# Transformer layer with sink self-attention, cross-attention and quantised feed-forward

A Trainium2 kernel in raw Bass, and a series of changes to it. Each change is traced through the code, then its result is given.

The kernel runs `NG` = 8 trips of four sequences each, and every engine has its own `Fori` loop over the trips. The tensor engine fills four PSUM slots of two banks each, and the scalar and vector engines read them out, splitting values into high and low float16 parts. Per slot, `full` counts tiles filled and `free`, from a start of 1, counts tiles read out; `claim`, `filled` and `drained` turn a tile's place in its slot into a count to wait for. The sync engine loads inputs, passes the rotated queries and keys through DRAM scratch and stores the results. The GpSimd engine adds rotary terms and does part of the rounding, and a vector-engine semaphore, `v_self`, orders that engine's own dependent steps.

## The inputs

The reference program's inputs, by name, type and shape:

~~~text
x: float32 [32, 100, 256]
ctx_512: float32 [32, 1444, 64]
L0_attn_qkv_w: float32 [3072, 256]
L0_attn_qkv_b: float32 [3072]
L0_attn_out_w: float32 [256, 2048]
L0_attn_out_b: float32 [256]
L0_attn_sinks: float32 [32]
L0_xattn_Wq: float32 [256, 256]
L0_xattn_Wkv_expand: float32 [512, 64]
L0_xattn_Wout: float32 [256, 256]
L0_ffn_w_gate: float32 [704, 256]
L0_ffn_w_up: float32 [704, 256]
L0_ffn_w_down: float32 [256, 704]
L0_ffn_up_reorder_index: int32 [256]
L0_ffn_down_reorder_index: int32 [704]
~~~

## The kernel

This version passes the check below. Parts that the changes do not touch are left out, as marked.

~~~python
from contextlib import ExitStack
import math
import numpy as np
import concourse.bass as bass
from concourse import mybir
F32, F16, BF16, I32 = mybir.dt.float32, mybir.dt.float16, mybir.dt.bfloat16, mybir.dt.int32
ALU, ACT, AX = mybir.AluOpType, mybir.ActivationFunctionType, mybir.AxisListType
P = 128
B, T, D = 32, 100, 256
G = 4
NG = B // G
N = G * T
CD = D // P
NH, NKV, HD = 32, 8, 64
QUADS = (NH + NKV) // 4
XH, XD, L = 16, 16, 64
F = 704
FC = -(-F // P)
FL = F - (FC - 1) * P
FH = F // 2
W = 96
XS = XD + 1
XVW = (XH - 1) * XS + W
WS = 64.0
EPS = 1e-5
FP8_MAX = 448.0
SUB = 1.5 * 2.0 ** 14
NEG = -1e30
SLOTS = 4
KINDS = {"a": (NH, 1.0 / math.sqrt(HD)), "c": (XH, 1.0 / math.sqrt(XD))}
# ... lines 31 to 46 left out
def ffn_tiles():
    out = []
    for b in range(G):
        out += [("f", "qT", b, 0), ("f", "G", b, 0), ("f", "U", b, 0)]
        if b:
            out += [("f", "tT", b - 1, 0), ("f", "D", b - 1, 0)]
    return out + [("f", "tT", G - 1, 0), ("f", "D", G - 1, 0)]
QUAD_ORDER = [8, 9] + list(range(8))
Q_Y = [1, 2, 4, 6]
Q_T = [3, 5, 7, 8]
PREP_V0 = 2 + FC + CD + 4
PREP_N = [11] * (2 * FC) + [12] * CD
VBASE = [PREP_V0 + sum(PREP_N[:n]) for n in range(len(PREP_N))]
PREP_VALL = PREP_V0 + sum(PREP_N)
def group_tiles():
    out = [("xT", 1)]
    out += [("qk", u) for u in QUAD_ORDER]
    out += [("v", b) for b in range(G)]
    out += attention_tiles("a")
    out += [("xT", 2), ("ctxT",), ("xq",), ("xk",)]
    out += [("xv", b) for b in range(G)]
    out += attention_tiles("c")
    out += ffn_tiles()
    return out
HI_TILES = [t for t in group_tiles() if t[0] in ("xT", "ctxT", "xq", "xk") or t[1:2] == ("OT",)]
V_STEPS = 3 * 8 + 2 * 2 * G + (2 * NH // 8 + XH // 8) * G + (G + 4) + G * (1 + 4 + 1)
CONST_ALL = 16 * 14
def build(nc, io):
# ... lines 75 to 78 left out
    with ExitStack() as ctx:
        def sb(name, shape, dt):
            return ctx.enter_context(nc.sbuf_tensor(name, shape, dt))
        def sem(name):
            return ctx.enter_context(nc.semaphore(name))
        slot = [ctx.enter_context(nc.psum_tensor(f"slot{s}", [P, 2, 512], F32)) for s in range(SLOTS)]
# ... lines 85 to 98 left out
        sinT = sb("sinT", [P, N], F32)
        bqk = sb("bqk", [P, 2 * QUADS], F32)
        bv_bc = sb("bv_bc", [T, 512], F32)
        bo_bc = sb("bo_bc", [T, D], F32)
# ... lines 103 to 108 left out
        MB = [sb(f"maskT_m{i}", [T + 3, NH * T], BF16) for i in range(2)]
        X = sb("X", [T, G, D], F32)
        XN = sb("XN", [T, G, D], F32)
        OUT = sb("OUT", [T, G, D], F32)
        xT = [sb(f"xT_{k}", [P, CD, N], F16) for k in ("hi", "lo")]
        ROT = sb("rope_terms", [P, 2 * 4 * N], F32)
        SUM = sb("rope_sums", [P, 2 * 2 * N], F32)
        R = [sb(f"split{i}", [P, 4, N], F16) for i in range(2)]
        QA = [sb(f"QA{i}", [P, NH * 2 * T], F16) for i in range(2)]
        KA = [sb(f"KA{i}", [P, NKV, 2 * T], F16) for i in range(2)]
        KB = [sb(f"KB{i}", [P, NKV, 2 * T], F16) for i in range(2)]
        V = sb("V", [T, G, NKV, W], F32)
        PR = sb("probs", [T, 2 * 8 * T], F32)
        ON = sb("attn_out", [T, NH * HD], F32)
        OT = [sb(f"attn_outT_{k}", [P, 16, T], F16) for k in ("hi", "lo")]
        C0 = sb("ctx_rows", [T, G, L], F32)
        CT = sb("ctxT", [P, N], F16)
        XV = sb("XV", [T, G, XVW], F32)
        qT = sb("qT", [P, CD, T], F16)
        tT = sb("tT", [P, FC, T], F16)
        stats = sb("stats", [T, G, 6], F32)
        mv = sb("mv", [T, G, 2], F32)
        ve = sb("var_eps", [T, G], F32)
        rstd = sb("rstd", [T, G], F32)
        mx = [sb(f"row_max{i}", [T, NH], F32) for i in range(2)]
        sm = [sb(f"sink_shift{i}", [T, NH], F32) for i in range(2)]
        es = [sb(f"sink_exp{i}", [T, NH], F32) for i in range(2)]
        MR = [sb(f"neg_max{i}", [NH, 3, T], BF16) for i in range(2)]
        mr_rest = sb("mr_rest", [NH, T], F32)
        den = sb("den", [T, 2, 8], F32)
        rden = sb("rden", [T, 2, 8], F32)
        ry = sb("ry", [T, G], F32)
        rry = sb("rry", [T, G], F32)
        ky = sb("ky", [T, G], F32)
        kMy = sb("kMy", [T, G], F32)
        sx = sb("sx", [T, G], F32)
        rt = sb("rt", [T, G], F32)
        rrt = sb("rrt", [T, G], F32)
        kt = sb("kt", [T, G], F32)
        kMt = sb("kMt", [T, G], F32)
# ... lines 149 to 152 left out
        XQ = QA[0][:].rearrange("p (h n) -> p h n", h=XH)
        XK = QA[1][:].rearrange("p (h n) -> p h n", h=XH)
# ... lines 155 to 185 left out
        wdown_ld = sem("wdown_ld")
        full = [sem(f"slot_full{s}") for s in range(SLOTS)]
        free = [sem(f"slot_free{s}") for s in range(SLOTS)]
        x_ld, c_ld, out_st = sem("x_ld"), sem("ctx_ld"), sem("out_st")
        ln_var, ln_rstd, xn_rdy = sem("ln_var"), sem("ln_rstd"), sem("xn_rdy")
        hi_rdy = sem("hi_rdy")
        rope_sum, rope_hi, rope_lo = sem("rope_sum"), sem("rope_hi"), sem("rope_lo")
        sc_w = [sem(f"scratch_write{i}") for i in range(2)]
        xsc_w = sem("x_scratch_write")
        qa_ld = [sem(f"qa_ld{i}") for i in range(2)]
        xqk_ld = sem("xqk_ld")
        xk_zero = sem("xk_zero")
        s_done = sem("self_scores_done")
        mr_rdy = sem("mr_rdy")
        mb_ld = [sem(f"mb_ld{i}") for i in range(2)]
        sm_rdy, es_rdy = sem("sm_rdy"), sem("es_rdy")
        xb_rdy = sem("xb_rdy")
        yk_rdy, tk_rdy = sem("yk_rdy"), sem("tk_rdy")
        abs_rdy, qs_rdy, q_rdy = sem("abs_rdy"), sem("qs_rdy"), sem("q_rdy")
        g_rdy, th_rdy, w_rdy, t_rdy = sem("g_rdy"), sem("th_rdy"), sem("w_rdy"), sem("t_rdy")
        out_rdy = sem("out_rdy")
        stood = sem("stood")
        v_self = sem("dve_step")
        def claim(it, *t):
            return free[slot_of[t]], it, uses[slot_of[t]], use_of[t] + 1
        def filled(it, *t):
            return full[slot_of[t]], it, uses[slot_of[t]], use_of[t] + 1
        def drained(it, *t):
            return free[slot_of[t]], it, uses[slot_of[t]], use_of[t] + 2
        def wait(eng, *positions):
            for i, (s, it, per_group, k) in enumerate(positions):
                if not any(s is s2 and (k2, j) > (k, i) for j, (s2, _, _, k2) in enumerate(positions) if j != i):
                    eng.wait_ge(s, it * per_group + k)
        def tile(*t):
            return slot[slot_of[t]]
        def full_sem(*t):
            return full[slot_of[t]]
        def free_sem(*t):
            return free[slot_of[t]]
        def stand(eng):
            eng.sem_inc(stood, 1)
        consts = [(cosT[:], io["cosT"]), (sinT[:], io["sinT"]), (bqk[:], io["bqk"]), (bv_bc[:], io["bv"]),
                  (bo_bc[:], io["bo"]), (sink_bc[:], io["sinks"]), (id32[:], io["id32"]),
# ... lines 229 to 239 left out
        NS = len(splits)
        wrows = [(m, c, P if c < FC - 1 else FL, D) for m in ("g", "u") for c in range(FC)]
        wrows += [("d", c, P, F) for c in range(CD)]
        sc = io["scratch"]
# ... lines 244 to 246 left out
        def _(sp):
# ... lines 248 to 260 left out
            def load_self(it, p):
                for k in range(4):
                    src = sc[it, 0:8, :, k, 2 * T * p:2 * T * (p + 1)].rearrange("u (h f) t -> f (u h) t", h=4)
                    sp.dma_start(qa[p][32 * k:32 * k + 32], src).then_inc(qa_ld[p], 16)
                for row, k, dst in ((0, 0, KA), (32, 1, KA), (64, 0, KA), (96, 1, KA), (0, 2, KB), (32, 3, KB)):
                    src = sc[it, 8:10, :, k, 2 * T * p:2 * T * (p + 1)].rearrange("u (h f) t -> f (u h) t", h=4)
                    sp.dma_start(dst[p][row:row + 32], src).then_inc(qa_ld[p], 16)
            def load_neg_max(it, kind, b):
                h = KINDS[kind][0]
                sp.wait_ge(mr_rdy, it * 2 * G + ((kind == "c") * G + b + 1))
                stand(sp)
                for k in range(3):
                    sp.dma_start(MB[b % 2][T + k:T + k + 1, 0:h * T], MR[b % 2][0:h, k, :]).then_inc(mb_ld[b % 2], 16)
            with sp.Fori(0, NG) as it:
                sp.dma_start(X[:], io["x"][it].rearrange("b t d -> t b d")).then_inc(x_ld, 16)
                sp.dma_start(C0[:], io["ctx"][it].rearrange("b t d -> t b d")).then_inc(c_ld, 16)
                for n, u in enumerate(QUAD_ORDER):
                    sp.wait_ge(rope_lo, it * QUADS + (n + 1))
                    stand(sp)
                    sp.dma_start(sc[it, u], R[n % 2][:]).then_inc(sc_w[n % 2], 16)
                for i in range(2):
                    sp.wait_ge(sc_w[i], it * (16 * QUADS // 2) + 16 * QUADS // 2)
                    stand(sp)
                for p in range(2):
                    load_self(it, p)
                for b in range(G):
                    load_neg_max(it, "a", b)
                wait(sp, drained(it, "xq"))
                stand(sp)
                sp.dma_start(xsc[it, 0].rearrange("k c p n -> p (k c) n"), R[0][:]).then_inc(xsc_w, 16)
                wait(sp, drained(it, "xk"))
                stand(sp)
                sp.dma_start(xsc[it, 1].rearrange("k c p n -> p (k c) n"), R[1][:]).then_inc(xsc_w, 16)
                sp.wait_ge(xsc_w, it * 32 + 32)
                stand(sp)
                sp.wait_ge(xk_zero, it + 1)
                stand(sp)
                for i, dst in ((0, XQ), (1, XK)):
                    for row, k in enumerate((0, 1, 0) if i == 0 else (0, 0, 1)):
                        src = xsc[it, i, k].rearrange("c (h r) n -> r (c h) n", h=8)
                        sp.dma_start(dst[16 * row:16 * row + 16], src).then_inc(xqk_ld, 16)
                for b in range(G):
                    load_neg_max(it, "c", b)
                for b in range(G):
                    sp.wait_ge(out_rdy, it * G + (b + 1))
                    stand(sp)
                    sp.dma_start(io["out"][it, b], OUT[:, b, :]).then_inc(out_st, 16)
                sp.wait_ge(out_st, it * 16 * G + 16 * G)
                stand(sp)
        @block.tensor
        def _(pe):
            for which, chunks, cols, o in (("d", FC, F, 0), ("u", CD, D, FC)):
                for c in range(chunks):
                    k = FL if which == "d" and c == FC - 1 else P
                    pe.wait_ge(prep_v, 3 + o + c)
                    for h in range(2):
                        w = cols // 2
                        last = pe.matmul(slot[0 if which == "d" else 1][:, h, 0:w], ones_b[0:k, :],
                                         onehot[0:k, h * w:(h + 1) * w], start=(c == 0), stop=(c == chunks - 1))
                    last.then_inc(prep_p, 1)
# ... lines 321 to 333 left out
            def product(out, a, b, pairs, first=True, last=True):
                for i, (x, y) in enumerate(pairs):
                    ins = pe.matmul(out, a(x), b(y), start=(first and i == 0), stop=(last and i == len(pairs) - 1))
                return ins
            HL = ((0, 0), (0, 1), (1, 0))
            def rows_to_columns(it, n):
                t = ("xT", n)
                pe.wait_ge(xn_rdy, it * 2 + n)
                wait(pe, claim(it, *t))
                for c in range(CD):
                    for b in range(G):
                        ins = pe.transpose(tile(*t)[:, c, b * T:(b + 1) * T], XN[:, b, c * P:(c + 1) * P], id32[0:T, 0:T])
                ins.then_inc(full_sem(*t), 1)
            def qk_quad(it, u):
                wait(pe, claim(it, "qk", u),
                     drained(it, "xT", 1))
                for h in range(2):
                    col = u * 256 + h * P
                    for c in range(CD):
                        ins = product(tile("qk", u)[:, h, 0:N], lambda i: wqk[i][:, c, col:col + P],
                                      lambda i: xT[i][:, c, :], HL, c == 0, c == CD - 1)
                ins.then_inc(full_sem("qk", u), 1)
            def v_rows(it, b):
                wait(pe, claim(it, "v", b))
                for c in range(CD):
                    ins = product(tile("v", b)[0:T, 0, :], lambda i: xT[i][:, c, b * T:(b + 1) * T],
                                  lambda i: wv[i][:, c, :], HL, c == 0, c == CD - 1)
                ins.then_inc(full_sem("v", b), 1)
            def cols(b):
                return slice((b % 2) * T, (b % 2) * T + T)
            def scores_for_max(it, kind, b, j):
# ... lines 365 to 370 left out
                for k in range(2):
                    pe.matmul(tile(*t)[0:T, k, 0:4 * T], idb[0:T, :], maskM[:], start=True, stop=False)
                    for h in range(4):
                        head = 8 * j + 4 * k + h
                        if kind == "a":
                            q, key = qa[b // 2][:, head, cols(b)], KA[b // 2][:, head // 4, cols(b)]
                        else:
                            q, key = XQ[:, head, b * T:(b + 1) * T], XK[:, head, b * T:(b + 1) * T]
                        ins = pe.matmul(tile(*t)[0:T, k, h * T:(h + 1) * T], q, key, start=False, stop=(h == 3))
                ins.then_inc(full_sem(*t), 1)
            def max_columns(it, kind, b):
                t = (kind, "mT", b, 0)
                h = KINDS[kind][0]
                wait(pe, claim(it, *t),
                     drained(it, kind, "M", b, h // 8 - 1))
                pe.transpose(tile(*t)[0:h, 0, 0:T], mx[b % 2][:, 0:h], id32[0:T, 0:T]).then_inc(full_sem(*t), 1)
            def scores(it, kind, b, j):
# ... lines 388 to 391 left out
                for k in range(2):
# ... lines 393 to 395 left out
                    if kind == "a":
                        q = qa[b // 2][:, h0:h0 + 4, cols(b)]
                        pe.matmul(out, KA[b // 2][:, h0 // 4, cols(b)], q, start=False, stop=False)
                        ins = pe.matmul(out, KB[b // 2][:, h0 // 4, cols(b)], q, start=False, stop=True)
                    else:
                        for h in range(4):
                            c = slice(b * T, (b + 1) * T)
# ... lines 403 to 405 left out
            def values(it, kind, b, j):
                t = (kind, "V", b, j)
                wait(pe, claim(it, *t),
                     drained(it, kind, "S", b, j),
                     drained(it, "v" if kind == "a" else "xv", b))
                for i in range(8):
                    head = 8 * j + i
                    v = V[:, b, head // 4, :] if kind == "a" else XV[:, b, head * XS:head * XS + W]
                    ins = pe.matmul(tile(*t)[0:T, i // 4, (i % 4) * W:(i % 4) * W + W],
                                    probs[:, j % 2, i * T:(i + 1) * T], v, start=True, stop=True)
                    if i == 0 and (b, j) == (G - 1, KINDS[kind][0] // 8 - 1):
                        if kind == "a":
                            ins.then_inc(s_done, 1)
                ins.then_inc(full_sem(*t), 1)
            def outputs_to_columns(it, kind, b, j):
                t = (kind, "OT", b, j)
                n = 8 if kind == "a" else CD
                wait(pe, claim(it, *t),
                     drained(it, kind, "V", b, KINDS[kind][0] // 8 - 1))
                for i in range(n):
                    c = 8 * j + i
                    ins = pe.transpose(tile(*t)[:, i // 4, (i % 4) * T:(i % 4 + 1) * T], ON[:, c * P:(c + 1) * P], id32[0:T, 0:T])
                ins.then_inc(full_sem(*t), 1)
            def project(it, kind, b):
                t = (kind, "Y", b, 0)
                n, w = (16, wo) if kind == "a" else (CD, wxo)
                wait(pe, claim(it, *t), *(drained(it, kind, "OT", b, j) for j in range(2 if kind == "a" else 1)))
                for c in range(n):
                    ins = product(tile(*t)[0:T, 0, 0:D], lambda i: OT[i][:, c, :], lambda i: w[i][:, c, :],
                                  HL, c == 0, c == n - 1)
                ins.then_inc(full_sem(*t), 1)
            def cross_inputs(it):
                t = ("ctxT",)
                pe.wait_ge(c_ld, it * 16 + 16)
                wait(pe, claim(it, *t))
                stand(pe)
                for b in range(G):
                    ins = pe.transpose(tile(*t)[0:L, 0, b * T:(b + 1) * T], C0[:, b, :], id32[0:T, 0:T])
# ... lines 444 to 451 left out
                wait(pe, claim(it, "xk"),
                     drained(it, "ctxT"))
                for m in range(CD):
                    ins = product(tile("xk")[:, m, 0:N], lambda i: wkv[i][:, m * P:(m + 1) * P], lambda i: CT[:],
# ... lines 456 to 525 left out
        def _(act):
# ... lines 527 to 536 left out
            def hi_of(it, t, out, src, scale=1.0):
                wait(act, filled(it, *t))
                act.activation(out, src, ACT.Copy, scale=scale).then_inc(hi_rdy, 1)
            def attention(it, kind):
                h, scale = KINDS[kind]
                for t in attention_tiles(kind):
# ... lines 543 to 550 left out
                    elif what == "OT":
                        n = 8 if kind == "a" else CD
                        m = min(n, 4)
                        hi_of(it, t, OT[0][:, 8 * j:8 * j + n, :].rearrange("p (k c) t -> p k (c t)", c=m),
                              tile(*t)[:, 0:n // m, 0:m * T])
            with act.Fori(0, NG) as it:
                hi_of(it, ("xT", 1), xT[0][:], tile("xT", 1)[:, :, 0:N])
                for n, u in enumerate(QUAD_ORDER):
                    act.wait_ge(rope_sum, it * QUADS + (n + 1))
                    if n >= 2:
                        act.wait_ge(sc_w[n % 2], it * (8 * QUADS) + 16 * (n // 2))
                    act.activation(R[n % 2][:, 0:2, :], rsum[:, n % 2, :, :], ACT.Copy).then_inc(rope_hi, 1)
                attention(it, "a")
                hi_of(it, ("xT", 2), xT[0][:], tile("xT", 2)[:, :, 0:N])
                hi_of(it, ("ctxT",), CT[0:L, :], tile("ctxT")[0:L, 0, 0:N])
                for i, t in enumerate((("xq",), ("xk",))):
                    act.wait_ge(sc_w[i], it * (8 * QUADS) + 8 * QUADS)
                    hi_of(it, t, R[i][:, 0:2, :], tile(*t)[:, :, 0:N], 1.0 / WS)
                attention(it, "c")
# ... lines 570 to 593 left out
        def _(pool):
            pool.wait_ge(const_ld, CONST_ALL)
            for n, (m, c, rows, cols) in enumerate(wrows):
                if m == "d":
                    continue
                if n:
                    pool.wait_ge(prep_v, VBASE[n - 1] + 1)
                pool.indirect_dma_start(out=wf[0][0:rows, 0:D], out_offset=None, in_=io["w_gate" if m == "g" else "w_up"],
                                        in_offset=bass.IndirectOffsetOnAxis(ap=idx_d[0:rows, c:c + 1], axis=0)).then_inc(wrow_ld, 16)
            def rstd_of(it, n):
                pool.wait_ge(ln_var, it * 3 + n)
                pool.tensor_tensor(rstd[:], ve[:], half[:], ALU.pow).then_inc(ln_rstd, 1)
            with pool.Fori(0, NG) as it:
                rstd_of(it, 1)
                pool.wait_ge(xn_rdy, it * 2 + 1)
                pool.tensor_tensor(X[:], X[:], bo_bc[:].unsqueeze(1).broadcast_to([T, G, D]), ALU.add).then_inc(xb_rdy, 1)
                for n, u in enumerate(QUAD_ORDER):
                    i = n % 2
                    wait(pool, drained(it, "qk", u))
                    if n >= 2:
                        pool.wait_ge(rope_lo, it * QUADS + (n - 1))
                    pool.tensor_tensor(rsum[:, i, 0, :], rot[:, i, 0, :], rot[:, i, 1, :], ALU.subtract)
                    pool.tensor_tensor(rsum[:, i, 1, :], rot[:, i, 2, :], rot[:, i, 3, :], ALU.add).then_inc(rope_sum, 1)
                pool.wait_ge(s_done, it + 1)
                stand(pool)
                pool.memset(QA[1][:].bitcast(F32), 0.0).then_inc(xk_zero, 1)
                rstd_of(it, 2)
                rstd_of(it, 3)
                for b in range(G + 1):
                    if b < G:
                        pool.wait_ge(qs_rdy, it * 2 * G + Q_Y[b])
                        pool.tensor_tensor(yq[b % 2], yS, yM, ALU.subtract).then_inc(q_rdy, 1)
                        pool.wait_ge(w_rdy, it * G + (b + 1))
                        pool.tensor_tensor(us[b % 2], th[b % 2], us[b % 2], ALU.mult).then_inc(t_rdy, 1)
                    if b:
                        pool.wait_ge(qs_rdy, it * 2 * G + Q_T[b - 1])
                        pool.tensor_tensor(tq[(b - 1) % 2], tS, tM, ALU.subtract).then_inc(q_rdy, 1)
        @block.vector
        def _(dve):
            n_fill = [0]
            def fill(ins):
                n_fill[0] += 1
                ins.then_inc(fills, 1)
            for s in range(SLOTS):
                dve.sem_inc(free[s], 1)
            fill(dve.memset(half[:], -0.5))
            fill(dve.memset(ones_b[:], 1.0))
            for i in range(2):
                fill(dve.memset(KB[i][HD:P, :, :], 0.0))
            fill(dve.memset(V[:], 0.0))
            fill(dve.memset(XV[:], 0.0))
            dve.wait_ge(fills, n_fill[0])
            for b in range(G):
                fill(dve.memset(V[:, b, :, HD:HD + 1], 1.0))
# ... lines 648 to 653 left out
            def prep(ins):
                nv[0] += 1
                ins.then_inc(prep_v, 1)
            def prep_settled():
                dve.wait_ge(prep_v, nv[0])
# ... lines 659 to 661 left out
            for c in range(FC + CD):
                k = FL if c == FC - 1 else P
                w = F if c < FC else D
                if c:
                    dve.wait_ge(prep_p, c)
# ... lines 667 to 680 left out
            for n, (m, c, rows, cols) in enumerate(wrows):
# ... lines 682 to 708 left out
                if m == "d":
                    prep(dve.tensor_copy(wdT[:, 0:FC - 1, c * P:(c + 1) * P],
                                         s[:, 0, 0:(FC - 1) * P].rearrange("p (k n) -> p k n", n=P)))
                    prep(dve.tensor_copy(wdT[0:FL, FC - 1, c * P:(c + 1) * P], s[0:FL, 0, (FC - 1) * P:FC * P]))
                else:
                    wT = wgT if m == "g" else wuT
                    prep(dve.tensor_copy(wT[:, :, c * P:c * P + rows],
                                         s[:, 0, 0:CD * P].rearrange("p (k n) -> p k n", n=P)[:, :, 0:rows]))
                out = {"g": sg_bc, "u": su_bc, "d": sd_bc}[m][:, c * P:c * P + rows]
                if m == "u":
                    prep(dve.scalar_tensor_tensor(out=out, in0=slot[3][:, 0, 0:rows], scalar=4.0 / FP8_MAX,
                                                  in1=maskd[:, c * P:c * P + rows], op0=ALU.mult, op1=ALU.mult))
                else:
                    prep(dve.tensor_scalar(out, slot[3][:, 0, 0:rows], (4.0 if m == "g" else 2.0) / FP8_MAX, None, ALU.mult))
                prep_settled()
            assert nv[0] == PREP_VALL
            count = [0]
            def step(ins):
                count[0] += 1
                ins.then_inc(v_self, 1)
            def settled(it):
                dve.wait_ge(v_self, it * V_STEPS + count[0])
            def norm_stats(it, n):
                for b in range(G):
                    step(dve.bn_stats(stats[:, b, :], X[:, b, :]))
                settled(it)
                stand(dve)
                for b in range(G):
                    step(dve.bn_aggr(mv[:, b, :], stats[:, b, :]))
                settled(it)
                dve.tensor_scalar(ve[:], mv[:, :, 1], EPS, None, ALU.add).then_inc(ln_var, 1)
            def normalise(it, n):
                norm_stats(it, n)
                dve.wait_ge(ln_rstd, it * 3 + n)
                for b in range(G):
                    ins = dve.tensor_scalar(XN[:, b, :], X[:, b, :], mv[:, b, 0:1], rstd[:, b:b + 1], ALU.subtract, ALU.mult)
                ins.then_inc(xn_rdy, 1)
            def lo_of(it, t, out, src, hi, scale=None):
                dve.wait_ge(hi_rdy, it * len(HI_TILES) + (HI_TILES.index(t) + 1))
                if scale is None:
                    dve.tensor_tensor(out, src, hi, ALU.subtract).then_inc(free_sem(*t), 1)
                else:
                    dve.scalar_tensor_tensor(out=out, in0=src, scalar=scale, in1=hi, op0=ALU.mult,
                                             op1=ALU.subtract).then_inc(free_sem(*t), 1)
            def rope_terms(it, n, u):
                t, i = tile("qk", u), n % 2
                wait(dve, filled(it, "qk", u))
                if n >= 2:
                    dve.wait_ge(rope_sum, it * QUADS + (n - 1))
                for k, (h, table) in enumerate(((0, cosT), (1, sinT), (1, cosT), (0, sinT))):
                    ins = dve.scalar_tensor_tensor(out=rot[:, i, k, :], in0=t[:, h, 0:N], scalar=bqk[:, 2 * u + h:2 * u + h + 1],
                                                   in1=table[:], op0=ALU.add, op1=ALU.mult)
                ins.then_inc(free_sem("qk", u), 1)
            def rope_split(it, n):
                dve.wait_ge(rope_hi, it * QUADS + (n + 1))
                dve.tensor_tensor(R[n % 2][:, 2:4, :], rsum[:, n % 2, :, :], R[n % 2][:, 0:2, :],
                                  ALU.subtract).then_inc(rope_lo, 1)
            def attention(it, kind):
                nh, scale = KINDS[kind]
                hd = HD if kind == "a" else XD
                for t in attention_tiles(kind):
                    _, what, b, j = t
# ... lines 771 to 777 left out
                    elif what == "mT":
                        m, rest = MR[b % 2], mr_rest[0:nh, :]
                        step(dve.tensor_scalar(m[0:nh, 0, :], ps[0:nh, 0, 0:T], -1.0, None, ALU.mult))
                        settled(it)
                        dve.scalar_tensor_tensor(out=rest, in0=ps[0:nh, 0, 0:T], scalar=-1.0, in1=m[0:nh, 0, :],
                                                 op0=ALU.mult, op1=ALU.subtract).then_inc(free_sem(*t), 1)
                        wait(dve, drained(it, *t))
                        step(dve.tensor_copy(m[0:nh, 1, :], rest))
                        settled(it)
                        dve.tensor_tensor(m[0:nh, 2, :], rest, m[0:nh, 1, :], ALU.subtract).then_inc(mr_rdy, 1)
                        if kind == "a":
                            dve.scalar_tensor_tensor(out=sm[b % 2][:], in0=mx[b % 2][:], scalar=-scale, in1=sink_bc[:],
                                                     op0=ALU.mult, op1=ALU.add).then_inc(sm_rdy, 1)
                    elif what == "V":
                        v = ps[0:T, :, 0:4 * W].rearrange("p k (h w) -> p k h w", w=W)
                        r = rden[:, j % 2].rearrange("p (k h) -> p k h", k=2)
                        if kind == "a":
                            dve.wait_ge(es_rdy, it * G + (b + 1))
                            step(dve.tensor_tensor(den[:, j % 2].rearrange("p (k h) -> p k h", k=2), v[:, :, :, hd],
                                                   es[b % 2][:, 8 * j:8 * j + 8].rearrange("p (k h) -> p k h", k=2), ALU.add))
                            settled(it)
                            step(dve.reciprocal(rden[:, j % 2], den[:, j % 2]))
                        else:
                            step(dve.reciprocal(r, v[:, :, :, hd]))
                        settled(it)
                        dve.tensor_tensor(ON[:, 8 * j * hd:8 * (j + 1) * hd].rearrange("p (k h d) -> p k h d", k=2, h=4),
                                          v[:, :, :, 0:hd], r.unsqueeze(3).broadcast_to([T, 2, 4, hd]),
                                          ALU.mult).then_inc(free_sem(*t), 1)
                    elif what == "OT":
                        n = 8 if kind == "a" else CD
                        m = min(n, 4)
                        view = [OT[i][:, 8 * j:8 * j + n, :].rearrange("p (k c) t -> p k (c t)", c=m) for i in range(2)]
# ... lines 810 to 815 left out
            def round_rows(it, n_job, x, k, m, s):
                dve.wait_ge(abs_rdy, it * 2 * G + n_job)
                step(dve.tensor_scalar(m, m, SUB, None, ALU.max))
                settled(it)
                dve.scalar_tensor_tensor(out=s, in0=x, scalar=k, in1=m, op0=ALU.mult, op1=ALU.add).then_inc(qs_rdy, 1)
            with dve.Fori(0, NG) as it:
# ... lines 822 to 825 left out
                for n, u in enumerate(QUAD_ORDER):
                    rope_terms(it, n, u)
                    if n:
                        rope_split(it, n - 1)
                rope_split(it, QUADS - 1)
                for b in range(G):
                    wait(dve, filled(it, "v", b))
# ... lines 833 to 838 left out
                lo_of(it, ("xT", 2), xT[1][:], tile("xT", 2)[:, :, 0:N], xT[0][:])
                lo_of(it, ("ctxT",), CT[L:P, :], tile("ctxT")[0:L, 0, 0:N], CT[0:L, :])
                for i, t in enumerate((("xq",), ("xk",))):
                    lo_of(it, t, R[i][:, 2:4, :], tile(*t)[:, :, 0:N], R[i][:, 0:2, :], 1.0 / WS)
# ... lines 843 to 850 left out
                for b in range(G):
                    step(dve.scalar_tensor_tensor(out=XN[:, b, :], in0=X[:, b, :], scalar=mv[:, b, 0:1], in1=mask_u[0:T, :],
                                                  op0=ALU.subtract, op1=ALU.mult))
                settled(it)
                step(dve.tensor_reduce(ry[:], XN[:], AX.X, ALU.max, apply_absolute_value=True))
                settled(it)
                step(dve.reciprocal(rry[:], ry[:]))
                settled(it)
                dve.wait_ge(ln_rstd, it * 3 + 3)
                step(dve.tensor_scalar(ky[:], rry[:], FP8_MAX, None, ALU.mult))
                step(dve.scalar_tensor_tensor(out=sx[:], in0=ry[:], scalar=1.0 / FP8_MAX, in1=rstd[:], op0=ALU.mult, op1=ALU.mult))
                dve.tensor_scalar(kMy[:], rry[:], FP8_MAX * 2.0 ** 20, None, ALU.mult).then_inc(yk_rdy, 1)
                settled(it)
                for b in range(G + 1):
# ... lines 865 to 880 left out
                    if b:
                        c, i = b - 1, (b - 1) % 2
                        dve.wait_ge(t_rdy, it * G + b)
                        step(dve.tensor_reduce(rt[:, c:c + 1], us[i], AX.X, ALU.max, apply_absolute_value=True))
                        settled(it)
                        step(dve.reciprocal(rrt[:, c:c + 1], rt[:, c:c + 1]))
                        settled(it)
                        step(dve.tensor_scalar(kt[:, c:c + 1], rrt[:, c:c + 1], FP8_MAX, None, ALU.mult))
                        step(dve.scalar_tensor_tensor(out=st[:, c:c + 1], in0=rt[:, c:c + 1], scalar=1.0 / FP8_MAX,
                                                      in1=sx[:, c:c + 1], op0=ALU.mult, op1=ALU.mult))
                        dve.tensor_scalar(kMt[:, c:c + 1], rrt[:, c:c + 1], FP8_MAX * 2.0 ** 20, None, ALU.mult).then_inc(tk_rdy, 1)
                        settled(it)
                        round_rows(it, Q_T[c], us[i], kt[:, c:c + 1], tM, tS)
                        t = ("f", "D", c, 0)
                        wait(dve, filled(it, *t))
                        dve.scalar_tensor_tensor(out=OUT[:, c, :], in0=tile(*t)[0:T, 0, 0:D], scalar=st[:, c:c + 1],
                                                 in1=sd_bc[0:T, :], op0=ALU.mult, op1=ALU.mult).then_inc(free_sem(*t), 1)
                        wait(dve, drained(it, *t))
                        dve.tensor_tensor(OUT[:, c, :], OUT[:, c, :], X[:, c, :], ALU.add).then_inc(out_rdy, 1)
                assert count[0] == V_STEPS, count[0]
def rope_tables():
    theta, scaling, ntk_alpha, ntk_beta, icl = 150000.0, 32.0, 1.0, 32.0, 128
    d_half = HD // 2
    freq = theta ** (np.arange(0, HD, 2, dtype=np.float32) / HD)
    concentration = 0.1 * math.log(scaling) + 1.0
# ... lines 906 to 912 left out
    freqs = np.outer(np.arange(T, dtype=np.float32), inv_freq)
    return (np.cos(freqs) * concentration).astype(np.float32).T, (np.sin(freqs) * concentration).astype(np.float32).T
def kernel(**inputs):
    import ml_dtypes
# ... lines 917 to 919 left out
    def chunked(w):
        return w.T.reshape(-1, P, w.shape[0]).transpose(1, 0, 2)
    def rope_rows(w):
        return w.reshape(QUADS, 4, 2, HD // 2, -1).transpose(0, 2, 1, 3, 4).reshape(QUADS * 256, -1)
    def index_columns(idx, n):
        out = np.zeros(n * P, idx.dtype)
        out[:idx.size] = idx
        return out.reshape(n, P).T
    qk = (NH + NKV) * HD
    w, bias = x["L0_attn_qkv_w"], x["L0_attn_qkv_b"]
# ... lines 930 to 932 left out
    arrays = {
# ... lines 934 to 940 left out
        "wkvT": np.tile(x["L0_xattn_Wkv_expand"].T, (2, 1)),
# ... lines 942 to 948 left out
        "cosT": np.tile(cos / np.float32(WS), (4, G)), "sinT": np.tile(sin / np.float32(WS), (4, G)),
        "id32": np.eye(P, dtype=np.float32),
        "iota": np.tile(np.arange(F, dtype=np.float32), (P, 1)),
        "maskM": np.tile(mask, (1, 4)), "maskT": np.tile(mask.T, (1, NH)),
# ... lines 953 to 956 left out
    io = {k: nc.dram_tensor(f"in_{k}", v.shape, mybir.dt.from_np(v.dtype), kind="ExternalInput").ap()
          for k, v in arrays.items()}
    io["scratch"] = nc.dram_tensor("rotated_qk", (NG, QUADS, P, 4, N), F16, kind="Internal").ap()
    io["xscratch"] = nc.dram_tensor("cross_qk", (NG, 2, 2, CD, P, N), F16, kind="Internal").ap()
    io["out"] = nc.dram_tensor("out", (NG, G, T, D), F32, kind="ExternalOutput").ap()
# ... lines 962 to 965 left out
~~~

## The check

Each version is built for the chip and then run in the instruction-level simulator with its race detector on. The run must end, and the outputs must be finite and agree with the reference within bounds. A version can fail by a data race (a PSUM bank conflict among them), a semaphore race, a deadlock, NaN or inf, wrong values, a read of memory that it has not written, or a refusal by the build. The simulator fills memory that was never written with NaN and refuses most reads of bytes that still belong to an earlier tile.

## Change 1, to the kernel above

~~~diff
--- before.py
+++ after.py
@@ -196,6 +196,7 @@
         xqk_ld = sem("xqk_ld")
         xk_zero = sem("xk_zero")
         s_done = sem("self_scores_done")
+        xs_done = sem("cross_scores_done")
         mr_rdy = sem("mr_rdy")
         mb_ld = [sem(f"mb_ld{i}") for i in range(2)]
         sm_rdy, es_rdy = sem("sm_rdy"), sem("es_rdy")
@@ -207,11 +208,11 @@
         stood = sem("stood")
         v_self = sem("dve_step")
         def claim(it, *t):
-            return free[slot_of[t]], it, uses[slot_of[t]], use_of[t] + 1
+            return free[slot_of[t]], it, uses[slot_of[t]], use_of[t]
         def filled(it, *t):
             return full[slot_of[t]], it, uses[slot_of[t]], use_of[t] + 1
         def drained(it, *t):
-            return free[slot_of[t]], it, uses[slot_of[t]], use_of[t] + 2
+            return free[slot_of[t]], it, uses[slot_of[t]], use_of[t] + 1
         def wait(eng, *positions):
             for i, (s, it, per_group, k) in enumerate(positions):
                 if not any(s is s2 and (k2, j) > (k, i) for j, (s2, _, _, k2) in enumerate(positions) if j != i):
@@ -272,7 +273,11 @@
                 for k in range(3):
                     sp.dma_start(MB[b % 2][T + k:T + k + 1, 0:h * T], MR[b % 2][0:h, k, :]).then_inc(mb_ld[b % 2], 16)
             with sp.Fori(0, NG) as it:
+                sp.wait_ge(out_rdy, it * G)
+                stand(sp)
                 sp.dma_start(X[:], io["x"][it].rearrange("b t d -> t b d")).then_inc(x_ld, 16)
+                sp.wait_ge(full[slot_of[("ctxT",)]], it * uses[slot_of[("ctxT",)]])
+                stand(sp)
                 sp.dma_start(C0[:], io["ctx"][it].rearrange("b t d -> t b d")).then_inc(c_ld, 16)
                 for n, u in enumerate(QUAD_ORDER):
                     sp.wait_ge(rope_lo, it * QUADS + (n + 1))
@@ -281,6 +286,8 @@
                 for i in range(2):
                     sp.wait_ge(sc_w[i], it * (16 * QUADS // 2) + 16 * QUADS // 2)
                     stand(sp)
+                sp.wait_ge(xs_done, it)
+                stand(sp)
                 for p in range(2):
                     load_self(it, p)
                 for b in range(G):
@@ -305,8 +312,7 @@
                     sp.wait_ge(out_rdy, it * G + (b + 1))
                     stand(sp)
                     sp.dma_start(io["out"][it, b], OUT[:, b, :]).then_inc(out_st, 16)
-                sp.wait_ge(out_st, it * 16 * G + 16 * G)
-                stand(sp)
+            sp.wait_ge(out_st, 16 * B)
         @block.tensor
         def _(pe):
             for which, chunks, cols, o in (("d", FC, F, 0), ("u", CD, D, FC)):
@@ -414,8 +420,7 @@
                     ins = pe.matmul(tile(*t)[0:T, i // 4, (i % 4) * W:(i % 4) * W + W],
                                     probs[:, j % 2, i * T:(i + 1) * T], v, start=True, stop=True)
                     if i == 0 and (b, j) == (G - 1, KINDS[kind][0] // 8 - 1):
-                        if kind == "a":
-                            ins.then_inc(s_done, 1)
+                        ins.then_inc(s_done if kind == "a" else xs_done, 1)
                 ins.then_inc(full_sem(*t), 1)
             def outputs_to_columns(it, kind, b, j):
                 t = (kind, "OT", b, j)
@@ -557,6 +562,8 @@
                 hi_of(it, ("xT", 1), xT[0][:], tile("xT", 1)[:, :, 0:N])
                 for n, u in enumerate(QUAD_ORDER):
                     act.wait_ge(rope_sum, it * QUADS + (n + 1))
+                    if n == 0:
+                        act.wait_ge(xsc_w, it * 32)
                     if n >= 2:
                         act.wait_ge(sc_w[n % 2], it * (8 * QUADS) + 16 * (n // 2))
                     act.activation(R[n % 2][:, 0:2, :], rsum[:, n % 2, :, :], ACT.Copy).then_inc(rope_hi, 1)
@@ -610,6 +617,8 @@
                 for n, u in enumerate(QUAD_ORDER):
                     i = n % 2
                     wait(pool, drained(it, "qk", u))
+                    if n == 0:
+                        pool.wait_ge(rope_lo, it * QUADS)
                     if n >= 2:
                         pool.wait_ge(rope_lo, it * QUADS + (n - 1))
                     pool.tensor_tensor(rsum[:, i, 0, :], rot[:, i, 0, :], rot[:, i, 1, :], ALU.subtract)
@@ -634,8 +643,6 @@
             def fill(ins):
                 n_fill[0] += 1
                 ins.then_inc(fills, 1)
-            for s in range(SLOTS):
-                dve.sem_inc(free[s], 1)
             fill(dve.memset(half[:], -0.5))
             fill(dve.memset(ones_b[:], 1.0))
             for i in range(2):
@@ -753,6 +760,8 @@
             def rope_terms(it, n, u):
                 t, i = tile("qk", u), n % 2
                 wait(dve, filled(it, "qk", u))
+                if n == 0:
+                    dve.wait_ge(rope_sum, it * QUADS)
                 if n >= 2:
                     dve.wait_ge(rope_sum, it * QUADS + (n - 1))
                 for k, (h, table) in enumerate(((0, cosT), (1, sinT), (1, cosT), (0, sinT))):
@@ -893,6 +902,8 @@
                         round_rows(it, Q_T[c], us[i], kt[:, c:c + 1], tM, tS)
                         t = ("f", "D", c, 0)
                         wait(dve, filled(it, *t))
+                        if c == 0:
+                            dve.wait_ge(out_st, it * 16 * G)
                         dve.scalar_tensor_tensor(out=OUT[:, c, :], in0=tile(*t)[0:T, 0, 0:D], scalar=st[:, c:c + 1],
                                                  in1=sd_bc[0:T, :], op0=ALU.mult, op1=ALU.mult).then_inc(free_sem(*t), 1)
                         wait(dve, drained(it, *t))
~~~

The change drops the initial increment of `free`, lowers `claim` and `drained` to match, and replaces the end-of-iteration wait on `out_st` with separate waits at several buffers. Two things are to be checked: whether every buffer rewritten in the next iteration is protected from its last readers, and whether the counts of `claim` and `drained` equal the increments that `free` receives.

The load of `X` waits for `out_rdy` at `it * G`, counted by the four adds that read `X` last. `C0` waits for its slot's `full` count, which includes the earlier transposes. `load_self` waits for `xs_done`, raised by a matmul behind the last cross scores, and matmuls complete in program order. Before `R` is rewritten, `xsc_w` must be `it * 32`, two stores of 16. `rsum` waits for `rope_lo` at `it * QUADS`, all ten `rope_split` reads; `rot` waits for ten `rope_sum`. `OUT` waits for `out_st` at `it * 16 * G`, four stores of 16 per trip. The closing `16 * B` is 512, the total of eight trips. Each of these rewrites therefore follows the readers named here. Other buffers are rewritten by work that starts from `X` in `norm_stats`, and the load of `X` is behind the last add of the trip before.

`free` now starts at 0 and gains 1 per tile. For a tile with `use_of` k, `claim` asks for `it` full groups plus k, exactly the releases before it in the slot. `drained` asks for one more, the tile's own. For the first tile these are 0 and 1. Thresholds and start value fell by the same 1, so both waits keep their meaning.

Verdict: it passes the check.

Result: the version passed the check.

## Change 2, on top of change 1

~~~diff
--- before.py
+++ after.py
@@ -760,8 +760,6 @@
             def rope_terms(it, n, u):
                 t, i = tile("qk", u), n % 2
                 wait(dve, filled(it, "qk", u))
-                if n == 0:
-                    dve.wait_ge(rope_sum, it * QUADS)
                 if n >= 2:
                     dve.wait_ge(rope_sum, it * QUADS + (n - 1))
                 for k, (h, table) in enumerate(((0, cosT), (1, sinT), (1, cosT), (0, sinT))):
@@ -902,8 +900,6 @@
                         round_rows(it, Q_T[c], us[i], kt[:, c:c + 1], tM, tS)
                         t = ("f", "D", c, 0)
                         wait(dve, filled(it, *t))
-                        if c == 0:
-                            dve.wait_ge(out_st, it * 16 * G)
                         dve.scalar_tensor_tensor(out=OUT[:, c, :], in0=tile(*t)[0:T, 0, 0:D], scalar=st[:, c:c + 1],
                                                  in1=sd_bc[0:T, :], op0=ALU.mult, op1=ALU.mult).then_inc(free_sem(*t), 1)
                         wait(dve, drained(it, *t))
~~~

The change removes the vector engine's wait on `rope_sum` at `n == 0` in `rope_terms` and its wait on `out_st` before the first write to `OUT`. Two things are to be checked: whether the previous iteration's reads of `rot` are ordered before `rope_terms` rewrites it, and whether the previous iteration's stores from `OUT` have completed before `OUT` is written again.

The GpSimd engine raises `rope_sum` after reading `rot[:, i, ...]` for a quad. The scalar engine waits for that count before it raises `rope_hi`, and `rope_split` on the vector engine waits for `rope_hi`. The trip's last call, `rope_split(it, QUADS - 1)`, needs `rope_hi` at `(it + 1) * QUADS`, so all ten quads' reads of `rot` are over by then. The next trip's `rope_terms` is behind it in the same in-order queue, so `rot` is safe.

The stores from `OUT` are issued by the sync engine, on its one queue, before all of its own DMAs of the next trip. Among these are the `sc[it, u]` stores, 128 partitions each, which run on all 16 DMA engines. The Trainium skill's DMA page states that, in one queue of one DMA engine, a later descriptor's completion means an earlier one has finished reading. The scalar engine waits for `sc_w[i]` at `it * (8 * QUADS) + 8 * QUADS`, the full 80 per trip, before the `("xq",)` copy. `lo_of` waits for that copy through `hi_rdy`, and only afterwards does the vector engine write `OUT`. The old rows have been read.

Verdict: it passes the check.

Result: the version passed the check.

## Change 3, on top of change 1

~~~diff
--- before.py
+++ after.py
@@ -135,8 +135,8 @@
         es = [sb(f"sink_exp{i}", [T, NH], F32) for i in range(2)]
         MR = [sb(f"neg_max{i}", [NH, 3, T], BF16) for i in range(2)]
         mr_rest = sb("mr_rest", [NH, T], F32)
-        den = sb("den", [T, 2, 8], F32)
-        rden = sb("rden", [T, 2, 8], F32)
+        den = sb("den", [T, 8], F32)
+        rden = sb("rden", [T, 8], F32)
         ry = sb("ry", [T, G], F32)
         rry = sb("rry", [T, G], F32)
         ky = sb("ky", [T, G], F32)
@@ -799,13 +799,13 @@
                                                      op0=ALU.mult, op1=ALU.add).then_inc(sm_rdy, 1)
                     elif what == "V":
                         v = ps[0:T, :, 0:4 * W].rearrange("p k (h w) -> p k h w", w=W)
-                        r = rden[:, j % 2].rearrange("p (k h) -> p k h", k=2)
+                        r = rden[:].rearrange("p (k h) -> p k h", k=2)
                         if kind == "a":
                             dve.wait_ge(es_rdy, it * G + (b + 1))
-                            step(dve.tensor_tensor(den[:, j % 2].rearrange("p (k h) -> p k h", k=2), v[:, :, :, hd],
+                            step(dve.tensor_tensor(den[:].rearrange("p (k h) -> p k h", k=2), v[:, :, :, hd],
                                                    es[b % 2][:, 8 * j:8 * j + 8].rearrange("p (k h) -> p k h", k=2), ALU.add))
                             settled(it)
-                            step(dve.reciprocal(rden[:, j % 2], den[:, j % 2]))
+                            step(dve.reciprocal(rden[:], den[:]))
                         else:
                             step(dve.reciprocal(r, v[:, :, :, hd]))
                         settled(it)
~~~

The change replaces the two alternating halves of `den` and `rden` with a single buffer each, used by every "V" tile. Two things are to be checked: whether the multiply into `ON` has finished reading `rden` before the next tile's `reciprocal` rewrites it, and whether `reciprocal` has finished reading `den` before the next tile's add rewrites it.

The multiply into `ON` reads `r`, a view of `rden`, and ends in `.then_inc(free_sem(*t), 1)`. It is not wrapped in `step`, and the `settled(it)` in front of it covers the `reciprocal` but not the multiply. For kind "c" the next "V" tile begins with `step(dve.reciprocal(r, v[:, :, :, hd]))`, with no `settled` before it in the branch. In `values`, the fill of that tile waits for its own slot, its scores and `xv`. With `XH // 8` = 2 tiles per sequence, tile j = 1 writes the same eight columns of `rden` as tile j = 0, and in the last sequence, where no "mT" tile with its `settled` stands between the two, tile j = 0's multiply may still be reading them. Queue order is no substitute: the Trainium skill's VectorE page says that an op which is not held starts before its predecessor has finished. The write to `rden` is unordered against that read.

`den` is used only for kind "a". There `step(dve.reciprocal(rden[:], den[:]))` is counted, and `settled(it)` follows it before the multiply. The next tile's add into `den` comes later still, so this buffer is ordered. The fault is `rden` alone.

Verdict: it fails with a data race.

Result: the version failed with a data race.

~~~text
RaceCondition: Single-core race (core 0)
WRITE(rden) without proper synchronization with prior op READ(rden) which is DVE instruction #431, but this WRITE is only synchronized with DVE instructions through #430.
Prior Instruction I-3909 : DVE TensorTensor wait:S[dve_step]>=R[DVE_tmp_3906] out=[dt.float32@attn_out_set:[[2048, 100], [1, 128]]] in=[dt.float32@slot3_set:[[1024, 100], [512, 2], [96, 4], [1, 16]], dt.float32@rden_set:[[8, 100], [1, 8], [0, 16]]] op=AluOpType.mult  update:S[slot_free3]++1
Current Instruction I-3913 : DVE Reciprocal wait:S[slot_full0]>=R[DVE_tmp_3910] out=[dt.float32@rden_set:[[8, 100], [1, 8]]] in=[dt.float32@slot0_set+16:[[1024, 100], [512, 2], [96, 4]]]  update:S[dve_step]++1
~~~
